# A change to a kernel

A Trainium2 kernel in raw Bass. Each change is traced through the code before it is run; then its result is given, and at the end why.

## The inputs

The reference program's inputs, by name, type and shape:

~~~text
x: float32 [8, 112, 256]
ctx_512: float32 [8, 375, 128]
L0_attn_Wih_q: float32 [1024, 256]
L0_attn_Whh_q: float32 [1024, 256]
L0_attn_b_q: float32 [1024]
L0_attn_Wih_k: float32 [1024, 256]
L0_attn_Whh_k: float32 [1024, 256]
L0_attn_b_k: float32 [1024]
L0_attn_Wq1: float32 [64, 256]
L0_attn_bq1: float32 [64]
L0_attn_Wq2: float32 [1024, 64]
L0_attn_bq2: float32 [1024]
L0_attn_Wk1: float32 [64, 256]
L0_attn_bk1: float32 [64]
L0_attn_Wk2: float32 [256, 64]
L0_attn_bk2: float32 [256]
L0_attn_Wv: float32 [256, 256]
L0_attn_bv: float32 [256]
L0_attn_Wo: float32 [256, 1024]
L0_xattn_Wq: float32 [256, 256]
L0_xattn_bq: float32 [256]
L0_xattn_Wk: float32 [128, 256]
L0_xattn_bk: float32 [256]
L0_xattn_Wv: float32 [128, 256]
L0_xattn_bv: float32 [256]
L0_ffn_w_gate: int32 [768, 256]
L0_ffn_w_up: int32 [768, 256]
L0_ffn_w_down: int32 [256, 768]
L1_attn_Wq: float32 [256, 256]
L1_attn_bq: float32 [256]
L1_attn_Wk: float32 [256, 256]
L1_attn_bk: float32 [256]
L1_attn_Wv: float32 [256, 256]
L1_attn_bv: float32 [256]
L1_attn_Wo: float32 [256, 256]
L1_attn_bo: float32 [256]
L1_xattn_Wq: float32 [256, 256]
L1_xattn_bq: float32 [256]
L1_xattn_Wk: float32 [128, 256]
L1_xattn_bk: float32 [256]
L1_xattn_Wv: float32 [128, 256]
L1_xattn_bv: float32 [256]
L1_xattn_Wo: float32 [256, 256]
L1_xattn_bo: float32 [256]
L1_ffn_gate_w: float32 [9, 256]
L1_ffn_dyn_gate_w: float32 [8, 128, 256]
L1_ffn_dyn_up_w: float32 [8, 128, 256]
L1_ffn_dyn_down_w: float32 [8, 256, 128]
L1_ffn_sh_gate_w: float32 [1, 512, 256]
L1_ffn_sh_up_w: float32 [1, 512, 256]
L1_ffn_sh_down_w: float32 [1, 256, 512]
L2_attn_Wq: float32 [256, 1024]
L2_attn_Wk: float32 [256, 512]
L2_attn_Wv: float32 [256, 512]
L2_attn_Wo: float32 [1024, 256]
L2_xattn_ln1_g: float32 [256]
L2_xattn_ln1_b: float32 [256]
L2_xattn_ln2_g: float32 [256]
L2_xattn_ln2_b: float32 [256]
L2_xattn_a1_wq: float32 [16, 256, 32]
L2_xattn_a1_wk: float32 [16, 256, 32]
L2_xattn_a1_wv: float32 [16, 256, 32]
L2_xattn_a1_li1_w: float32 [512, 256]
L2_xattn_a1_li1_b: float32 [256]
L2_xattn_a1_lnx_g: float32 [256]
L2_xattn_a1_lnx_b: float32 [256]
L2_xattn_a1_lny_g: float32 [256]
L2_xattn_a1_lny_b: float32 [256]
L2_xattn_a1_ln3_g: float32 [256]
L2_xattn_a1_ln3_b: float32 [256]
L2_xattn_a1_li2_w: float32 [256, 1024]
L2_xattn_a1_li2_b: float32 [1024]
L2_xattn_a1_li3_w: float32 [1024, 256]
L2_xattn_a1_li3_b: float32 [256]
L2_xattn_a2_wq: float32 [16, 256, 32]
L2_xattn_a2_wk: float32 [16, 128, 32]
L2_xattn_a2_wv: float32 [16, 128, 32]
L2_xattn_a2_li1_w: float32 [512, 256]
L2_xattn_a2_li1_b: float32 [256]
L2_xattn_a2_lnx_g: float32 [256]
L2_xattn_a2_lnx_b: float32 [256]
L2_xattn_a2_lny_g: float32 [128]
L2_xattn_a2_lny_b: float32 [128]
L2_xattn_a2_ln3_g: float32 [256]
L2_xattn_a2_ln3_b: float32 [256]
L2_xattn_a2_li2_w: float32 [256, 1024]
L2_xattn_a2_li2_b: float32 [1024]
L2_xattn_a2_li3_w: float32 [1024, 256]
L2_xattn_a2_li3_b: float32 [256]
L2_ffn_w1_w: float32 [1024, 256]
L2_ffn_w1_s: float32 [1024]
L2_ffn_w2_w: float32 [1024, 256]
L2_ffn_w2_s: float32 [1024]
L2_ffn_h1_w: float32 [1024, 1024]
L2_ffn_h1_s: float32 [1024]
L2_ffn_h2_w: float32 [1024, 1024]
L2_ffn_h2_s: float32 [1024]
L2_ffn_w3_w: float32 [256, 1024]
L2_ffn_w3_s: float32 [256]
L3_attn_Wp: float32 [256, 40]
L3_attn_bp: float32 [40]
L3_attn_Wv: float32 [256, 256]
L3_attn_Wo: float32 [256, 256]
L3_xattn_Wq: float32 [256, 256]
L3_xattn_Wkv: float32 [512, 128]
L3_xattn_Wo: float32 [256, 256]
L3_ffn_gate_w: float32 [1024, 256]
L3_ffn_up_w: float32 [1024, 256]
L3_ffn_down_w: float32 [256, 1024]
L3_ffn_s_in: float32 [1]
L3_ffn_s_in_down: float32 [1]
~~~

## The kernel

This version passes the check below. Parts that the changes do not touch are left out, as marked.

~~~python
import numpy as np
import concourse.bass as bass
import concourse.mybir as mybir
from concourse.alu_op_type import AluOpType as ALU
F32 = mybir.dt.float32
BF16 = mybir.dt.bfloat16
I32 = mybir.dt.int32
ACT = mybir.ActivationFunctionType
AX = mybir.AxisListType.X
P = 128
B, S, D = 8, 112, 256
T = B * S
KD = D // P
CK, CD = 375, 128
CC = 3
CR = CK // CC
HALF = B // 2
HT = HALF * S
EPS = 1e-5
MASKED = -1e30
CHUNKS = [(c * CR, CR) for c in range(CC)]
class Signal:
    def __init__(self, nc, stack, name, step=1):
        self.sem = stack.enter_context(nc.semaphore(name))
        self.step, self.sent, self.base = step, 0, 0
    def up(self):
        self.sent += self.step
        return self.sem, self.step
    def __call__(self, n):
        return self.sem, self.base + n * self.step
    def now(self):
        return self.sem, self.sent
    def count(self):
        return (self.sent - self.base) // self.step
class Signals:
    def __init__(self, nc, stack):
        self.every = []
        def new(name):
            self.every.append(Signal(nc, stack, name))
            return self.every[-1]
        self.stage_done = new("stage_done")
        self.vstep = new("vstep")
        self.gstep = new("gstep")
        self.astep = new("astep")
        self.stat_ready = new("stat_ready")
        self.rstd_ready = new("rstd_ready")
# ... lines 47 to 52 stand in the diff
        self.k_full = new("k_full")
        self.k_ready = new("k_ready")
        self.v_full = new("v_full")
        self.v_ready = new("v_ready")
        self.sc_full = new("sc_full")
        self.masked = new("masked")
        self.nmax_ready = new("nmax_ready")
        self.exp_done = new("exp_done")
        self.divided = new("divided")
        self.pt_full = new("pt_full")
        self.pt_ready = new("pt_ready")
        self.pt_v = new("pt_v")
        self.pt_a = new("pt_a")
        self.val_full = new("val_full")
        self.own_ready = new("own_ready")
        self.o_ready = new("o_ready")
        self.oT_full = new("oT_full")
        self.oT_ready = new("oT_ready")
        self.y_full = new("y_full")
        self.y_read = new("y_read")
        self.x_ready = new("x_ready")
        self.x3_ready = new("x3_ready")
        self.x3T_full = new("x3T_full")
        self.x3T_ready = new("x3T_ready")
        self.xm_ready = new("xm_ready")
        self.hid_full = new("hid_full")
        self.hid_ready = new("hid_ready")
        self.near_full = new("near_full")
        self.near_ready = new("near_ready")
        self.rot_ready = new("rot_ready")
        self.up_full = new("up_full")
        self.silu_ready = new("silu_ready")
        self.h_ready = new("h_ready")
        self.down_full = new("down_full")
        self.gates_full = new("gates_full")
        self.gates_sum = new("gates_sum")
        self.gates_in = new("gates_in")
        self.act_sig = new("act_sig")
        self.act_tanh = new("act_tanh")
        self.cell_ready = new("cell_ready")
        self.tc_ready = new("tc_ready")
        self.h_parts = new("h_parts")
        self.h_kept = new("h_kept")
        self.whh_a = new("whh_a")
        self.whh_g = new("whh_g")
        self.route_in = new("route_in")
        self.route_out = new("route_out")
        self.count_full = new("count_full")
        self.rows_ready = new("rows_ready")
        self.sel_ready = new("sel_ready")
        self.diff_ready = new("diff_ready")
        self.exps_ready = new("exps_ready")
        self.shared_u = new("shared_u")
        self.shared_h = new("shared_h")
        self.acc_ready = new("acc_ready")
        self.ctx_stat = new("ctx_stat")
        self.ctx_rstd = new("ctx_rstd")
        self.cn_ready = new("cn_ready")
        self.cT_full = new("cT_full")
        self.cT_ready = new("cT_ready")
        self.path_full = new("path_full")
        self.path_ready = new("path_ready")
        self.feat_ready = new("feat_ready")
        self.feat_full = new("feat_full")
        self.masked_g = new("masked_g")
        self.wq_ready = new("wq_ready")
        self.tp16_full = new("tp16_full")
        self.tp16_done = new("tp16_done")
        self.quant_ready = new("quant_ready")
        self.fn_ready = new("fn_ready")
        self.fT_full = new("fT_full")
        self.fT_ready = new("fT_ready")
        self.h_hi = new("h_hi")
        self.h_mid = new("h_mid")
        self.xw_in = new("xw_in")
        self.whh_scaled = new("whh_scaled")
        self.zeroed = new("zeroed")
        self.share_ready = new("share_ready")
        self.sums_ready = new("sums_ready")
        self.last_ready = new("last_ready")
# ... lines 133 to 147 left out
        self.mem, self.start, self.at, self.end = mem, start, start, start + words
# ... lines 149 to 175 left out
        self.nc, self.stack, self.ins, self.layouts, self.out = nc, stack, ins, layouts, out
# ... lines 177 to 180 left out
        ps = stack.enter_context(nc.psum_tensor("banks", [P, 8, 512], F32))
        self.mem, self.banks = mem, ps
        self.bank = lambda n, parts=P, cols=512: ps[0:parts, n, 0:cols]
# ... lines 184 to 190 left out
        self.A = Region(mem, whole.at, 22528)
# ... lines 192 to 206 left out
        self.at = {}
# ... lines 208 to 226 left out
        self.at[key] = n
# ... lines 228 to 260 left out
    SP, PE, A, V, G = nc.sync, nc.tensor, nc.scalar, nc.vector, nc.gpsimd
# ... lines 262 to 279 left out
def norm_half_rows(k, half, src, xn, before):
# ... lines 281 to 290 left out
    if before:
        V.wait_ge(*s.xT_full(2 * before))
# ... lines 293 to 295 left out
def norm_half_turned(k, xT, before, first=0):
    s, V = k.s, k.nc.vector
    for j in range(HALF // 2):
        V.wait_ge(*s.xT_full(2 * before + j + 1))
        V.tensor_copy(xT[:, :, 2 * j:2 * j + 2, :], k.bank(first + j, P, 2 * KD * S).rearrange(
            "p (j k s) -> p k j s", j=2, k=KD)).then_inc(*s.xT_ready.up())
# ... lines 302 to 314 left out
        ins = G.tensor_tensor(k.ahead, k.ahead, rows[0:S, n, :], op)
# ... lines 316 to 326 left out
def norm_half_pe(k, xn, before, first=0):
    s, PE = k.s, k.nc.tensor
    for j in range(HALF):
        if j % 2 == 0:
            k.fill(first + j // 2, s.xT_ready(2 * before + j // 2 + 1))
# ... lines 332 to 335 left out
        if j % 2:
            ins.then_inc(*s.xT_full.up())
class Attention:
# ... lines 339 to 424 left out
    def pe(self):
# ... lines 426 to 429 left out
        for step, b, i in self.order():
# ... lines 431 to 495 left out
            elif step == "xT":
# ... lines 497 to 499 left out
                bank = k.next_bank(("xT", b), s.xT_ready(b + 1))
                for t in range(KD):
                    ins = k.tp(k.bank(bank, P, KD * S)[:, t * S:(t + 1) * S], xn[:, t * P:(t + 1) * P])
                ins.then_inc(*s.xT_full.up())
            elif step == "q":
                PE.wait_ge(*s.xT_ready(b + 1))
# ... lines 506 to 531 left out
    def wait_keys(self, b):
        self.nc.tensor.wait_ge(*self.s.xT_ready(b + 1))
    def key_source(self):
        return [self.xT[:, j, :] for j in range(KD)]
    def act(self):
        k, s, A = self.k, self.s, self.nc.scalar
        H, Q, G, C, nk = self.H, self.Q, self.G, self.C, self.nk
        self.act_begin()
        for step, b, i in self.order():
            u = self.bufs[b % 2]
            if step == "scores" and self.wide:
# ... lines 543 to 546 left out
                A.activation(self.P_both[gi % 2][:, n % Q, :], k.bank((b * H + n) % 3, S, nk), ACT.Exp,
                             bias=u["nmax"][:, n:n + 1], scale=1.0,
                             accum_out=u["total"][:, n:n + 1]).then_inc(*s.exp_done.up())
            elif step == "weigh":
# ... lines 551 to 558 left out
                for h in range(Q):
                    A.activation(P_sb[:, h, :], src[:, h, :], ACT.Exp, bias=u["nmax"][:, n + h:n + h + 1], scale=1.0,
# ... lines 561 to 568 left out
            elif step == "k":
# ... lines 570 to 574 left out
                else:
                    for t in range(n):
                        ins = A.activation(kT[:, t0 + t, :], bk[:, t * nk:(t + 1) * nk], ACT.Identity,
                                           bias=self.k_bias[:, t0 + t:t0 + t + 1], scale=1.0)
                    ins.then_inc(*s.k_ready.up())
            else:
                self.act_more(step, b, i, u)
    def act_more(self, step, b, i, u):
        pass
    def dve(self):
# ... lines 585 to 587 left out
        for step, b, i in self.order():
# ... lines 589 to 609 left out
            elif step == "turn" and i[1] != 1:
                (g, c), gi = i, b * G + i[0]
                rows, PT_sb = self.chunks[c][1], self.PT_both[gi % 2]
                pt = k.bank(4 + c if self.wide else 4 + g % 2, rows, Q * S)
# ... lines 614 to 616 left out
                if self.keepT is not None:
                    V.tensor_tensor(PT_sb[0:rows, c, :].rearrange("p (h s) -> p h s", h=Q),
                                    pt.rearrange("p (h s) -> p h s", h=Q),
                                    self.keepT[0:rows, :].unsqueeze(1).broadcast_to([rows, Q, S]),
                                    ALU.mult).then_inc(*s.pt_v.up())
                else:
                    V.tensor_copy(PT_sb[0:rows, c, :], pt).then_inc(*s.pt_v.up())
# ... lines 624 to 677 left out
            elif step == "xT":
                V.wait_ge(*s.xT_full(b + 1))
# ... lines 680 to 694 left out
    def dve_query(self, b, u, ps):
# ... lines 696 to 699 left out
        if self.q_bias is None:
            V.tensor_scalar(q, ps, self.scale, None, ALU.mult).then_inc(*s.q_ready.up())
        else:
            V.scalar_tensor_tensor(out=q, in0=ps, scalar=self.scale,
# ... lines 704 to 731 left out
    def dve_turned(self, pt):
        self.nc.vector.tensor_copy(self.xT, pt).then_inc(*self.s.xT_ready.up())
# ... lines 734 to 737 left out
        for step, b, i in self.order():
# ... lines 739 to 756 left out
class Tiled(Attention):
# ... lines 758 to 760 left out
    def __init__(self, k):
        super().__init__(k)
# ... lines 763 to 780 left out
        for at, (b, g) in enumerate(groups):
# ... lines 782 to 809 left out
    def pe_more(self, step, b, i, u):
# ... lines 811 to 863 left out
        else:
            super().pe_more(step, b, i, u)
    def act_weigh(self, u, b, i, r):
        gi, n = 4 * b + i, self.head(i, r)
        self.nc.scalar.activation(self.P_both[gi % 2][:, r, :], self.k.bank(r, S, CK), ACT.Exp,
                                  bias=u["nmax"][:, 4 * i + r:4 * i + r + 1], scale=1.0,
                                  accum_out=u["total"][:, n:n + 1]).then_inc(*self.s.exp_done.up())
    def act_more(self, step, b, i, u):
        k, s, A = self.k, self.s, self.nc.scalar
        if step == "low":
            gi = 4 * b + i
            A.wait_ge(*s.nmax_ready(2 * gi + 1))
            if gi >= 2:
                A.wait_ge(*s.pt_full(CC * (gi - 1)))
            self.act_weigh(u, b, i, 0)
            self.act_weigh(u, b, i, 1)
        elif step == "high":
            A.wait_ge(*s.nmax_ready(2 * (4 * b + i) + 2))
            self.act_weigh(u, b, i, 2)
            self.act_weigh(u, b, i, 3)
        elif step == "turn4" and i[1] == 0:
            (g, c), gi = i, 4 * b + i[0]
            A.wait_ge(*s.pt_full(CC * gi + c + 1))
            if gi >= 2:
                A.wait_ge(*s.val_full(gi - 1))
            A.copy(self.PT_both[gi % 2][0:CR, c, :],
                   k.bank(k.at["turn", gi, c], CR, 4 * S)).then_inc(*s.pt_a.up())
        elif step == "inverse":
            A.wait_ge(*s.r_full(b + 1))
            if b:
                A.wait_ge(*s.oT_ready(b))
            A.copy(self.R.rearrange("p t s -> p (t s)"),
                   k.bank(k.at["inverse", b], P, self.tiles * S)).then_inc(*s.r_ready.up())
        else:
            super().act_more(step, b, i, u)
    def dve_more(self, step, b, i, u):
# ... lines 900 to 931 left out
        else:
            super().dve_more(step, b, i, u)
    def pool_more(self, step, b, i, u):
# ... lines 935 to 944 left out
        else:
            super().pool_more(step, b, i, u)
# ... lines 947 to 949 left out
    def dve_parity(self):
# ... lines 951 to 953 left out
        V.tensor_scalar(self.parity, self.parity, self.scale, None, ALU.mult).then_inc(*s.vstep.up())
# ... lines 955 to 960 left out
    def dve_query(self, b, u, ps):
        s, V = self.s, self.nc.vector
        if not self.par:
            return super().dve_query(b, u, ps)
# ... lines 965 to 972 left out
    def dve_value(self, u, i, rows, bk):
        s, V = self.s, self.nc.vector
        if not self.par:
            return super().dve_value(u, i, rows, bk)
# ... lines 977 to 996 left out
class TiledSelf(Tiled):
    nk = S
    keep = None
    def __init__(self, k):
        super().__init__(k)
# ... lines 1002 to 1038 left out
    def pe_more(self, step, b, i, u):
# ... lines 1040 to 1075 left out
        else:
            super().pe_more(step, b, i, u)
    def act_more(self, step, b, i, u):
        k, s, A = self.k, self.s, self.nc.scalar
        if step == "inverse":
            pass
        elif step == "weights":
            A.wait_ge(*s.nmax_ready(4 * b + i + 1))
            if b:
                A.wait_ge(*s.pt_full(4 * (b - 1) + i + 1))
            for g in range(4):
                n = self.head(g, i)
                A.activation(self.P_all[:, i, g, :], k.bank(i, S, 4 * S)[:, g * S:(g + 1) * S], ACT.Exp,
                             bias=u["nmax"][:, 4 * i + g:4 * i + g + 1], scale=1.0,
                             accum_out=u["total"][:, n:n + 1]).then_inc(*s.exp_done.up())
        elif step == "turned":
            if i:
                A.wait_ge(*s.pt_full(4 * b + i + 1))
                if b:
                    A.wait_ge(*s.val_full(b))
                A.copy(self.PT_all[:, i, :], k.bank(4 + i % 2, S, 4 * S)).then_inc(*s.pt_a.up())
        else:
            super().act_more(step, b, i, u)
    def dve_more(self, step, b, i, u):
# ... lines 1100 to 1123 left out
        else:
            super().dve_more(step, b, i, u)
    def pool_more(self, step, b, i, u):
# ... lines 1127 to 1131 left out
        else:
            super().pool_more(step, b, i, u)
DEPTH = 5
class Recurrence:
    GT = 8
    def __init__(self, k):
# ... lines 1138 to 1140 left out
        self.bias = k.load("l0a_bias", k.biases)
# ... lines 1142 to 1158 left out
        at = lambda first, n: flat[:, first - 3 * n * B:first + n * B].rearrange("p (s c) -> p s c", s=4)
# ... lines 1160 to 1166 left out
    def pe(self):
# ... lines 1168 to 1170 left out
        for half in range(2):
            PE.wait_ge(*s.xT_ready(2 * half + 2))
# ... lines 1173 to 1208 left out
    def act(self):
        k, s, A = self.k, self.s, self.nc.scalar
        A.wait_ge(*k.landed["l0a_whh"].now())
        for l in range(2):
            for at, n, scale in ((0, 4, 0.25), (4, 2, 0.5), (6, 2, 0.25)):
                blocks = self.raw[:, l, :, at * P:(at + n) * P]
                ins = A.activation(blocks, blocks, ACT.Copy, scale=scale)
# ... lines 1216 to 1225 left out
        for t in range(S):
            for l in range(2):
# ... lines 1228 to 1236 left out
                A.activation(self.tc[:, l], self.gates[:, l, 0], ACT.Tanh, scale=0.5).then_inc(*s.tc_ready.up())
# ... lines 1238 to 1265 left out
    def dve(self):
# ... lines 1267 to 1273 left out
        for half in range(2):
            for n in range(2 * GT):
# ... lines 1276 to 1279 left out
                V.tensor_scalar(dst, k.bank(at % 4, P, HT).rearrange("p (b t) -> p b t", b=HALF),
                                self.bias["b_lstm"][:, n:n + 1], 1.0 if g in (4, 5) else 0.5, ALU.add,
# ... lines 1282 to 1315 left out
class Causal(Attention):
# ... lines 1317 to 1322 left out
        self.P = [take(2, 4, S, parts=S) for _ in range(2)]
# ... lines 1324 to 1330 left out
        for step, b, i in self.order():
# ... lines 1332 to 1355 left out
    def act(self):
        k, s, A = self.k, self.s, self.nc.scalar
        for step, b, i in self.order():
            n = self.units * b + i
            if step == "exp":
                for h in range(2):
# ... lines 1362 to 1364 left out
                    for j in range(4):
                        at, weights = 4 * h + j, self.P[n % 2][:, h, j, :]
                        A.activation(weights, weights, ACT.Exp,
                                     bias=self.nmax[n % 2][:, at:at + 1], scale=1.0,
                                     accum_out=self.total[n % 2][:, at:at + 1]).then_inc(*s.exp_done.up())
            else:
                self.act_more(step, b, i)
# ... lines 1372 to 1374 left out
        for step, b, i in self.order():
# ... lines 1376 to 1404 left out
        for step, b, i in self.order():
# ... lines 1406 to 1416 left out
class L0Attn(Causal):
# ... lines 1418 to 1422 left out
    def __init__(self, k, lstm):
        super().__init__(k)
        self.w, self.bias, self.hs = lstm.w, lstm.bias, lstm.hs
# ... lines 1426 to 1484 left out
    def act_more(self, step, b, i):
        k, s, A = self.k, self.s, self.nc.scalar
        if step == "values":
            n = 2 * b + i
            A.wait_ge(*s.val_full(n + 1))
            if b >= 2:
                A.wait_ge(*s.y_full(b - 1))
            A.copy(self.oT[b % 2][:, 4 * i:4 * i + 4, :].rearrange("p t s -> p (t s)"),
                   k.bank(6 + n % 2, P, 4 * S)).then_inc(*s.oT_ready.up())
    def dve_begin(self):
        s, V = self.s, self.nc.vector
        V.tensor_scalar(self.bq2s, self.bias["bq2"], 0.125, None, ALU.mult).then_inc(*s.vstep.up())
        V.wait_ge(*s.vstep.now())
    def dve_more(self, step, b, i):
        k, s, V = self.k, self.s, self.nc.vector
        if step == "hid":
# ... lines 1501 to 1503 left out
            V.tensor_scalar(self.r1[:, i, :], k.bank(k.at["hid", b, i], P, S),
                            self.bias[("bq1", "bk1")[i]], 0.0, ALU.add, ALU.max).then_inc(*s.hid_ready.up())
# ... lines 1506 to 1514 left out
        elif step == "keys":
# ... lines 1516 to 1518 left out
            for h in range(2):
                V.tensor_tensor(self.kT[b % 2][:, 2 * h:2 * h + 2, :],
                                k.bank(k.at["keys", b, h], P, 2 * S).rearrange("p (t s) -> p t s", t=2),
                                self.bias["bk2"][:, 2 * h:2 * h + 2].unsqueeze(2).broadcast_to([P, 2, S]),
                                ALU.add).then_inc(*s.k_ready.up())
        elif step == "v":
# ... lines 1525 to 1527 left out
            V.tensor_tensor(self.v[b % 3], k.bank(k.at["v", b], S, D), self.bias["bv"][0:S, :],
# ... lines 1529 to 1536 left out
class CrossL0(Attention):
# ... lines 1538 to 1544 left out
        self.xn, self.xT, self.ctx = take(D, parts=S), two(KD, S), [take(CK) for _ in range(3)]
        self.q, self.kT, self.v = two(KD, S), two(KD, CK), [take(CC, D) for _ in range(3)]
        self.P, self.PT = two(CK, parts=S), take(CC, S)
# ... lines 1548 to 1570 left out
    def pe(self):
# ... lines 1572 to 1574 left out
        for step, b in self.order():
            xT, ctx = self.xT[b % 2], self.ctx[b % 3]
            if step == "xT":
                PE.wait_ge(*s.xn_ready(b + 1))
                bank = k.next_bank(("xT", b), s.xT_ready(b + 1))
                for t in range(KD):
                    ins = k.tp(k.bank(bank, P, KD * S)[:, t * S:(t + 1) * S], self.xn[:, t * P:(t + 1) * P])
                ins.then_inc(*s.xT_full.up())
# ... lines 1583 to 1594 left out
            elif step == "q":
                PE.wait_ge(*s.xT_ready(b + 1))
# ... lines 1597 to 1627 left out
    def act(self):
        k, s, A = self.k, self.s, self.nc.scalar
        A.wait_ge(*k.landed["l0x"].now())
        for step, b in self.order():
            if step == "xT":
                A.wait_ge(*s.xT_full(b + 1))
                if b >= 2:
                    A.wait_ge(*s.q_full(b - 1))
                A.copy(self.xT[b % 2].rearrange("p j s -> p (j s)"),
                       k.bank(k.at["xT", b], P, KD * S)).then_inc(*s.xT_ready.up())
# ... lines 1638 to 1641 left out
            elif step == "convert":
                A.wait_ge(*k.landed["l0f"].now())
                A.activation(*self.conversions[b], ACT.Copy, scale=1.0 / 127.0)
            elif step == "keys":
                if b >= 2:
                    A.wait_ge(*s.sc_full(b - 1))
                for t in range(KD):
                    A.wait_ge(*s.k_full(KD * b + t + 1))
                    A.activation(self.kT[b % 2][:, t, :], k.bank(k.at["keys", b, t], P, CK), ACT.Identity,
                                 bias=self.w["bk"][:, t:t + 1], scale=1.0).then_inc(*s.k_ready.up())
            elif step == "sc":
# ... lines 1653 to 1656 left out
                A.activation(self.P[b % 2], k.bank(b % 2, S, CK), ACT.Exp, bias=self.nmax[b % 2], scale=1.0,
                             accum_out=self.total[b % 2]).then_inc(*s.exp_done.up())
    def dve(self):
        k, s, V, w = self.k, self.s, self.nc.vector, self.w
        V.wait_ge(*k.landed["l0x"].now())
        for step, b in self.order():
            if step == "stats":
                self.dve_stats(k.x[:, b, :])
            elif step == "xn":
                if b:
                    V.wait_ge(*s.xT_full(b))
# ... lines 1668 to 1715 left out
        for step, b in self.order():
# ... lines 1717 to 1729 left out
class Cross(Tiled):
    hd = 16
    scale, k_pieces, qm = 0.25, KD, None
# ... lines 1733 to 1739 left out
    def __init__(self, k, pack):
        super().__init__(k)
# ... lines 1742 to 1744 left out
        self.xn, self.xT, self.ctx = take(D, parts=S), take(KD, S), take(2, CK)
# ... lines 1746 to 1765 left out
    def wait_keys(self, b):
        self.batch = b
        self.nc.tensor.wait_ge(*(self.k.ctx(b) if b else self.k.first_landed.now()))
    def key_source(self):
        return [self.ctx[:, self.batch % 2, :] if self.batch else self.k.first_ctx[:, 0:CK]]
class CrossL3(Cross):
    def __init__(self, k):
        super().__init__(k, "l3x")
        self.row_stats = Region(k.mem, k.small.at + 112, 16).take(16, parts=S)
    def order(self):
        for step in super().order():
# ... lines 1777 to 1782 left out
    def dve_more(self, step, b, i, u):
# ... lines 1784 to 1789 left out
        else:
            super().dve_more(step, b, i, u)
    def pool_more(self, step, b, i, u):
# ... lines 1793 to 1795 left out
        else:
            super().pool_more(step, b, i, u)
class L1Attn(TiledSelf):
    hd = 16
    scale, k_pieces, key_step, share, near, qm = 0.25, 1, 2, 0.6, True, None
# ... lines 1801 to 1806 left out
    def __init__(self, k):
        super().__init__(k)
        w = self.w = k.packs["l1a"]
        take = buffers(k.work, k.extra, k.extra_b)
        self.xn, self.xT = take(D, parts=S), take(KD, S)
# ... lines 1812 to 1825 left out
    def pe_more(self, step, b, i, u):
# ... lines 1827 to 1835 left out
        else:
            super().pe_more(step, b, i, u)
    def act_more(self, step, b, i, u):
        k, s, A = self.k, self.s, self.nc.scalar
        if step == "near":
            A.wait_ge(*s.near_full(b + 1))
            A.copy(u["near"].rearrange("p t s -> p (t s)"),
                   k.bank(k.at["near", b], P, KD * S)).then_inc(*s.near_ready.up())
        else:
            super().act_more(step, b, i, u)
    def pool_more(self, step, b, i, u):
# ... lines 1847 to 1851 left out
        else:
            super().pool_more(step, b, i, u)
class L2Attn(Causal):
# ... lines 1855 to 1857 left out
    def __init__(self, k):
        super().__init__(k)
        w = self.w = k.packs["l2a"]
        take = buffers(k.work, k.extra)
        self.xn, self.xT = take(D, parts=S), [take(KD, S) for _ in range(2)]
# ... lines 1863 to 1888 left out
    def pe_more(self, step, b, i):
        k, s, PE = self.k, self.s, self.nc.tensor
        xT = self.xT[b % 2]
        if step == "xT":
# ... lines 1893 to 1895 left out
            bank = k.next_bank(("xT", b), s.xT_ready(b + 1))
            for t in range(KD):
                ins = k.tp(k.bank(bank, P, KD * S)[:, t * S:(t + 1) * S], xn[:, t * P:(t + 1) * P])
            ins.then_inc(*s.xT_full.up())
        elif step == "rot":
            ww, c0 = ((self.w["wq"], 0), (self.w["wq"], 4), (self.w["wk"], 0))[i]
            PE.wait_ge(*s.xT_ready(b + 1))
# ... lines 1903 to 1908 left out
        elif step == "v":
            PE.wait_ge(*s.xT_ready(b + 1))
# ... lines 1911 to 1923 left out
    def act_more(self, step, b, i):
        k, s, A = self.k, self.s, self.nc.scalar
        if step == "turn":
            for h in range(2):
                A.wait_ge(*s.pt_full(2 * b + h + 1))
                if b:
                    A.wait_ge(*s.val_full(2 * (b - 1) + h + 1))
                self.copy_turned(A.copy, b, h).then_inc(*s.pt_ready.up())
        elif step == "values":
            for h in range(2):
                A.wait_ge(*s.val_full(2 * b + h + 1))
                if b:
                    A.wait_ge(*s.y_full(b))
                A.copy(self.oT[b % 2][:, 4 * h:4 * h + 4, :].rearrange("p t s -> p (t s)"),
                       k.bank(6 + h, P, 4 * S)).then_inc(*s.oT_ready.up())
        elif step == "v":
            A.wait_ge(*s.v_full(b + 1))
            if b >= 3:
                A.wait_ge(*s.val_full(2 * (b - 2)))
            A.copy(self.v[b % 3], k.bank(k.at["v", b], S, self.KV * P)).then_inc(*s.v_ready.up())
        elif step == "xT":
            A.wait_ge(*s.xT_full(b + 1))
            if b >= 2:
                A.wait_ge(*s.v_full(b - 1))
            A.copy(self.xT[b % 2].rearrange("p j s -> p (j s)"),
                   k.bank(k.at["xT", b], P, KD * S)).then_inc(*s.xT_ready.up())
    def dve_more(self, step, b, i):
# ... lines 1951 to 1959 left out
        elif step == "xn":
            if b:
                V.wait_ge(*s.xT_full(b))
# ... lines 1963 to 1978 left out
    def pool_more(self, step, b, i):
# ... lines 1980 to 1982 left out
        elif step == "ahead" and i == 1:
            G.wait_ge(*k.landed["l2x_rows"].now())
            G.wait_ge(*s.xT_full(1))
# ... lines 1986 to 1994 left out
class L2Block(Attention):
    H, hd = 16, 32
    scale, qm = float(np.float32(32) ** np.float32(-0.5)), None
# ... lines 1998 to 2014 left out
    def pe_more(self, step, b, i, u):
# ... lines 2016 to 2022 left out
        else:
            super().pe_more(step, b, i, u)
    def base(self, b):
        return self.xms[b % 3] if b else self.k.ahead
    def dve_stats(self, src):
        if src is not self.xo:
            self.nc.vector.wait_ge(*self.s.xm_ready(self.s.xl_ready.count()))
        super().dve_stats(src)
    def dve_finish(self, b, u, y):
        s, V = self.s, self.nc.vector
        V.wait_ge(*s.sh_ready(b + 1))
        if b:
            V.wait_ge(*s.x_ready(b))
        V.tensor_tensor(self.xo, y, self.shifted[b % 3], ALU.add).then_inc(*s.y_read.up())
        V.wait_ge(*s.y_read.now())
    def dve_scaled(self, dst, pt, gain, shift):
        V = self.nc.vector
        for j in range(KD):
            ins = V.tensor_scalar(dst[:, j, :], pt[:, j, :], self.f[:, gain + j:gain + j + 1],
                                  self.f[:, shift + j:shift + j + 1], ALU.mult, ALU.add)
        return ins
    def dve_more(self, step, b, i, u):
        k, s, V = self.k, self.s, self.nc.vector
        if step == "ln":
            self.dve_stats(self.entering(b))
        elif step == "xm" and b:
            if b >= 3:
                V.wait_ge(*s.x_ready(b - 2))
            self.dve_norm(self.entering(b), self.base(b)).then_inc(*s.xl_ready.up())
        elif step == "stats3":
            self.dve_stats(self.xo)
        elif step == "xn3":
            self.dve_norm(self.xo, self.xl).then_inc(*s.x3_ready.up())
        elif step == "xT3":
            V.wait_ge(*s.x3T_full(b + 1))
            pt = k.bank(k.at["xT3", b], P, KD * S).rearrange("p (k s) -> p k s", k=KD)
            self.dve_scaled(k.xnT[:, :, b, :], pt, self.ln3, self.ln3 + 2).then_inc(*s.x3T_ready.up())
        else:
            super().dve_more(step, b, i, u)
    def act_more(self, step, b, i, u):
        k, s, A = self.k, self.s, self.nc.scalar
        if step == "v" and i in self.v_by_act:
            rows, F = self.chunks[i][1], self.w_v.shape[2]
            A.wait_ge(*s.v_full(self.C * b + i + 1))
            A.copy(u["v"][0:rows, i, :], k.bank(k.at["v", b, i], rows, F)).then_inc(*s.v_ready.up())
        else:
            super().act_more(step, b, i, u)
    def dve_value(self, u, i, rows, bk):
        if i not in self.v_by_act:
            super().dve_value(u, i, rows, bk)
    def pool_more(self, step, b, i, u):
        s, G = self.s, self.nc.gpsimd
        if step == "xm":
            xm = self.base(b)
            if b:
                G.wait_ge(*s.xl_ready(b))
                G.tensor_tensor(xm, xm, self.row(self.ln), ALU.mult).then_inc(*s.gstep.up())
                G.wait_ge(*s.gstep.now())
                G.tensor_tensor(xm, xm, self.row(self.ln + 1), ALU.add).then_inc(*s.xm_ready.up())
                G.wait_ge(*s.xm_ready(b))
            G.tensor_tensor(self.shifted[b % 3], xm, self.row(self.lib), ALU.add).then_inc(*s.sh_ready.up())
        elif step == "y":
            G.wait_ge(*s.y_read(b + 1))
            G.tensor_tensor(self.k.acc[:, b, :], self.xo, self.base(b), ALU.add).then_inc(*s.x_ready.up())
        else:
            super().pool_more(step, b, i, u)
class L2Block1(L2Block, TiledSelf):
    k_pieces, key_step, v_by_act = 1, 4, (0,)
    lib, ln, ln3 = 4, 0, 8
    prologue = (("ln", 0, 1), ("xT", 0), ("xm", 0), ("xm", 0, 1), ("k", 0), ("q", 0), ("stats", 0, 1), ("xn", 0, 1))
    second = (("v", 0, 0), ("xT", 0, 1))
    plan = ((("k", 0, 1), ("xn3", 0, -1), ("ln", 0, 2)), (("q", 0, 1), ("xm", 0, 2)),
            (("v", 0, 1), ("xT3", 0, -1), ("stats", 0, 2)), (("xn", 0, 2),), (("xT", 0, 2), ("y", 0, 0), ("stats3", 0, 0)))
    tail = (("xn3", 0), ("xT3", 0))
    def __init__(self, k):
        self.keep = k.upper
        super().__init__(k)
        take = buffers(k.work, k.a_hi)
        k.acc = take(B, D, parts=S)
        k.after_acc = k.work.start + B * D
        self.xn, self.xT, self.yT, self.xo = take(D, parts=S), take(KD, S), take(KD, S), take(D, parts=S)
        self.oT, self.xl = take(4, S), take(D, parts=S)
        self.xms, self.shifted = [take(D, parts=S) for _ in range(3)], [take(D, parts=S) for _ in range(3)]
        self.take_self(take, [dict(q=take(4, S), kT=take(4, S), v=take(1, 512, parts=S)) for _ in range(2)])
        self.close_buffers(k, take)
        w = self.w
        self.w_q, self.w_k, self.w_v, self.w_out = w["a1_wq"], w["a1_wk"], w["a1_wv"], w["a1_li1"]
    def sp(self):
        fetch_first(self.k, "ctxN")
    def entering(self, b):
# ... lines 2113 to 2121 stand in the diff
    prologue = (("cstat", 0), ("cn", 0), ("xm", 0), ("xT", 0), ("q", 0), ("cT", 0), ("k", 0), ("k", 1))
    second = (("k", 2, 0), ("v", 0, 0), ("v", 1, 0), ("ln", 0, 1), ("xm", 0, 1), ("stats", 0, 1), ("xn", 0, 1))
    plan = ((("inverse", 0, -1), ("xT", 0, 1), ("cstat", 0, 1), ("v", 2, 0), ("cn", 0, 1)),
            (("k", 3, 0), ("ln", 0, 2), ("cT", 0, 1), ("y", 0, -1), ("xm", 0, 2)),
            (("q", 0, 1), ("k", 0, 1), ("stats3", 0, -1), ("k", 1, 1)),
            (("k", 2, 1), ("xn3", 0, -1), ("v", 0, 1), ("stats", 0, 2), ("xT3", 0, -1), ("v", 1, 1), ("xn", 0, 2)))
    epilogue = (("y", 0), ("stats3", 0), ("xn3", 0), ("xT3", 0))
    def __init__(self, k):
        super().__init__(k)
        take = buffers(Region(k.mem, k.after_acc, k.work.end - k.after_acc), k.a_hi, Region(k.mem, k.Bm.start, 8192))
        self.xn, self.xT, self.xo, self.xl = take(D, parts=S), take(KD, S), take(D, parts=S), take(D, parts=S)
        self.oT, self.ctx = take(4, S), take(CC, P)
        self.cn, self.cT, self.xms = take(CC, P), take(CK), [take(D, parts=S) for _ in range(3)]
        self.shifted = [take(D, parts=S) for _ in range(3)]
        self.take_tiled(take, [dict(q=take(4, S), kT=take(4, CK), v=take(CC, 512)) for _ in range(2)])
        self.cst = take(CC, 12)
        self.close_buffers(k, take)
        w = self.w
        self.w_q, self.w_k, self.w_v, self.w_out = w["a2_wq"], w["a2_wk"], w["a2_wv"], w["a2_li1"]
    def entering(self, b):
        return self.k.acc[:, b, :]
    def sp(self):
        k, s, SP = self.k, self.s, self.nc.sync
        for b in range(1, B):
            if b > 1:
                SP.wait_ge(*s.cn_ready(b))
            SP.dma_start(self.ctx[0:CR].rearrange("p c n -> p (c n)"), k.ins["ctxN"][b]).then_inc(*k.ctx.up())
    def rows_of(self, b):
        return self.ctx if b else self.k.first_ctx.rearrange("p (c n) -> p c n", c=CC)
    def dve_turned(self, pt):
        self.dve_scaled(self.xT, pt, 12, 14).then_inc(*self.s.xT_ready.up())
    def wait_keys(self, b):
        self.nc.tensor.wait_ge(*self.s.cT_ready(b + 1))
    def key_source(self):
        return [self.cT]
    def pe_more(self, step, b, i, u):
        k, s, PE = self.k, self.s, self.nc.tensor
        if step == "cT":
            PE.wait_ge(*s.cn_ready(b + 1))
            bank = k.next_bank(("cT", b), s.cT_ready(b + 1))
            for c in range(CC):
                ins = k.tp(k.bank(bank, P, CK)[:, c * CR:(c + 1) * CR], self.cn[0:CR, c, :])
            ins.then_inc(*s.cT_full.up())
        else:
            super().pe_more(step, b, i, u)
    def dve_more(self, step, b, i, u):
        k, s, V, cst, ctx = self.k, self.s, self.nc.vector, self.cst, self.rows_of(b)
        if step == "cstat":
            V.wait_ge(*(k.ctx(b) if b else k.first_landed.now()))
            for c in range(CC):
                ins = V.bn_stats(cst[0:CR, c, 0:6], ctx[0:CR, c, :])
            ins.then_inc(*s.vstep.up())
            V.wait_ge(*s.vstep.now())
            V.memset(cst[0:CR, 0, 10:11], 0.0)
            for c in range(CC):
                ins = V.bn_aggr(cst[0:CR, c, 6:8], cst[0:CR, c, 0:6])
            ins.then_inc(*s.vstep.up())
            V.wait_ge(*s.vstep.now())
            V.tensor_scalar(cst[0:CR, :, 8], cst[0:CR, :, 7], EPS, None, ALU.add).then_inc(*s.ctx_stat.up())
        elif step == "cT":
            V.wait_ge(*s.cT_full(b + 1))
            V.tensor_scalar(self.cT, k.bank(k.at["cT", b], P, CK), self.f[:, 20:21], self.f[:, 21:22],
                            ALU.mult, ALU.add).then_inc(*s.cT_ready.up())
        else:
            super().dve_more(step, b, i, u)
    def pool_more(self, step, b, i, u):
        s, G, cst = self.s, self.nc.gpsimd, self.cst
        if step == "cstat":
            G.wait_ge(*s.ctx_stat(b + 1))
            G.tensor_tensor(cst[0:CR, :, 9], cst[0:CR, :, 8], self.k.minus_half[0:CR, :].broadcast_to([CR, CC]),
                            ALU.pow).then_inc(*s.ctx_rstd.up())
        elif step == "cn":
            G.wait_ge(*s.ctx_rstd(b + 1))
            if b:
                G.wait_ge(*s.cT_full(b))
            for c in range(CC):
                ins = G.tensor_scalar(self.cn[0:CR, c, :], self.rows_of(b)[0:CR, c, :], cst[0:CR, c, 6:7], cst[0:CR, c, 9:10],
                                      ALU.subtract, ALU.mult)
            ins.then_inc(*s.cn_ready.up())
        else:
            super().pool_more(step, b, i, u)
class L3Attn(Attention):
# ... lines 2204 to 2211 left out
        self.xT = [take(KD, S) for _ in range(2)]
# ... lines 2213 to 2227 left out
    def pe(self):
# ... lines 2229 to 2231 left out
        for step, b in self.order():
            i = b % 2
            if step == "xT":
# ... lines 2235 to 2237 left out
                bank = k.next_bank(("xT", b), s.xT_ready(b + 1))
                for t in range(KD):
                    ins = k.tp(k.bank(bank, P, KD * S)[:, t * S:(t + 1) * S], xn[:, t * P:(t + 1) * P])
                ins.then_inc(*s.xT_full.up())
            elif step == "paths":
                PE.wait_ge(*s.xT_ready(b + 1))
# ... lines 2244 to 2290 left out
    def act(self):
        k, s, A = self.k, self.s, self.nc.scalar
        A.wait_ge(*k.landed["l3a"].now())
        for step, b in self.order():
            i = b % 2
            if step == "xT":
                A.wait_ge(*s.xT_full(b + 1))
                if b >= 2:
                    A.wait_ge(*s.v_full(b - 1))
                A.copy(self.xT[i].rearrange("p j s -> p (j s)"),
                       k.bank(k.at["xT", b], P, KD * S)).then_inc(*s.xT_ready.up())
            elif step == "paths":
# ... lines 2303 to 2305 left out
                A.activation(self.t[i].rearrange("p e h -> p (e h)"), k.bank(k.at["paths", b], S, self.H * DEPTH),
                             ACT.Tanh, bias=0.0, scale=0.5).then_inc(*s.path_ready.up())
            elif step == "feats":
# ... lines 2309 to 2313 left out
                A.activation(self.q[i].rearrange("p t s -> p (t s)"), bk, ACT.Copy, bias=0.0,
                             scale=self.w["coef"][:, 0:1]).then_inc(*s.q_ready.up())
            elif step == "scores":
# ... lines 2317 to 2319 left out
                A.activation(self.PT[i].rearrange("p r t s -> p r (t s)"), k.banks[0:S, 0:4, 0:KD * S], ACT.Exp,
                             bias=0.0, scale=1.0).then_inc(*s.exp_done.up())
    def dve(self):
        k, s, V = self.k, self.s, self.nc.vector
        for step, b in self.order():
# ... lines 2325 to 2327 left out
            elif step == "xn":
                if b >= 2:
                    V.wait_ge(*s.xT_full(b - 1))
# ... lines 2331 to 2360 left out
        for step, b in self.order():
# ... lines 2362 to 2382 left out
class Gated:
# ... lines 2384 to 2386 left out
    def gated_pe(self, i, xT, wg, wu):
        k, s, PE, n = self.k, self.s, self.nc.tensor, self.tiles
        flat = [xT[:, j].rearrange("p b s -> p (b s)") for j in range(KD)]
        if i:
            PE.wait_ge(*s.xT_ready(2))
# ... lines 2392 to 2399 left out
    def gated_act(self, i, scale=None):
        k, s, A, n = self.k, self.s, self.nc.scalar, self.tiles
        for t in range(n):
# ... lines 2403 to 2406 left out
            if scale is None:
                A.activation(self.g_sb[:, t % 2, :], k.bank(bk, P, HT), ACT.Silu).then_inc(*s.silu_ready.up())
            else:
                A.activation(self.g_sb[:, t % 2, :], k.bank(bk, P, HT), ACT.Silu,
                             scale=scale[:, t:t + 1]).then_inc(*s.silu_ready.up())
    def gated_dve(self, i, h, scale=None):
        k, s, V, n = self.k, self.s, self.nc.vector, self.tiles
        for t in range(n):
            bk, at = self.HALF_BANKS[t % 3], n * i + t
            V.wait_ge(*s.silu_ready(at + 1))
            if scale is None:
                V.tensor_tensor(h[:, t, :], self.g_sb[:, t % 2, :], k.bank(bk + 1, P, HT),
                                ALU.mult).then_inc(*s.h_ready.up())
            else:
                V.scalar_tensor_tensor(out=h[:, t, :], in0=k.bank(bk + 1, P, HT), scalar=scale[:, t:t + 1],
# ... lines 2422 to 2425 left out
        at = HALF * i + j
# ... lines 2427 to 2429 left out
class L0Ffn(Gated):
    tiles = 6
    def __init__(self, k):
        super().__init__(k)
# ... lines 2434 to 2492 left out
        self.tell(self.after().scalar_tensor_tensor(out=out, in0=a, scalar=scalar, in1=b, op0=op0, op1=op1), signal)
# ... lines 2494 to 2499 left out
class L1Ffn:
# ... lines 2501 to 2562 left out
    def pe_router(self, i):
        k, s, PE, E = self.k, self.s, self.nc.tensor, self.E
        norm_half_pe(k, self.xn, i)
        PE.wait_ge(*s.xT_ready(2 * i + 2))
# ... lines 2567 to 2591 left out
        s, A, E = self.s, self.nc.scalar, self.E
# ... lines 2593 to 2612 left out
        k, s, A, bank = self.k, self.s, self.nc.scalar, (2, 4)[n % 2]
# ... lines 2614 to 2723 left out
class GeluBlock:
# ... lines 2725 to 2753 left out
    def act(self):
        k, s, A = self.k, self.s, self.nc.scalar
        for i in range(2):
            if i:
                A.wait_ge(*s.down_full(HALF))
            for t in range(8):
                A.wait_ge(*s.up_full(8 * i + t + 1))
                A.activation(self.h[:, t, :], k.bank(t % 4, P, HT), ACT.Gelu, bias=self.b2[:, t:t + 1],
                             scale=1.0).then_inc(*s.h_ready.up())
# ... lines 2763 to 2780 left out
class L2Ffn(Gated):
    tiles = 8
    def __init__(self, k):
        super().__init__(k)
# ... lines 2785 to 2829 left out
    def act(self):
        k, s, A = self.k, self.s, self.nc.scalar
        A.wait_ge(*k.landed["l2f_scales"].now())
        for i in range(2):
            self.gated_act(i, self.sc["s1"])
            for n, (dst, sc) in enumerate(((self.h2, self.sc["h1s"]), (self.h1, self.sc["h2s"]))):
                for t in range(8):
                    A.wait_ge(*s.hid_full(16 * i + 8 * n + t + 1))
                    A.activation(dst[:, t, :], k.bank(self.dense_bank(t), P, HT), ACT.Gelu,
                                 scale=sc[:, t:t + 1]).then_inc(*s.hid_ready.up())
# ... lines 2840 to 2877 left out
def norm_row(k, b, st, after, signal, into=None, src=None):
# ... lines 2879 to 2971 left out
    def bank(self, n, name):
        it = self.tiles[name]
        return self.k.banks[:, 6 + n % 2, :].bitcast(BF16)[:, 0:it * P].rearrange("p (n r) -> p n r", n=it)
# ... lines 2975 to 2987 left out
        k, s, A = self.k, self.s, self.nc.scalar
# ... lines 2989 to 2992 left out
class L3Ffn:
# ... lines 2994 to 3005 left out
        self.xT = four_bit_rows(k)
# ... lines 3007 to 3010 left out
    def order(self):
# ... lines 3012 to 3025 left out
        for p in range(HALF):
            last = p == HALF - 1
            yield "scale", p
# ... lines 3029 to 3065 left out
    def dve(self):
# ... lines 3067 to 3069 left out
        for step, i in self.order():
# ... lines 3071 to 3089 left out
            elif step == "scale":
# ... lines 3091 to 3125 left out
    def pe(self):
        k, s, PE, wT = self.k, self.s, self.nc.tensor, self.wT
        PE.wait_ge(*s.wq_ready(1))
        for step, i in self.order():
            if step == "gate":
                half, j0 = divmod(i, HALF)
                PE.wait_ge(*s.xT_ready(half + 1))
# ... lines 3133 to 3138 left out
            elif step == "turn":
                kind, b = self.UNITS[i]
                if kind == "rows":
                    self.pe_turn(i, s.xT_ready(b + 1))
# ... lines 3143 to 3156 left out
    def act(self):
        k, s, A = self.k, self.s, self.nc.scalar
        A.wait_ge(*s.wq_ready(1))
        A.activation(self.sg[:, 0:1], self.minus, ACT.Silu)
        for step, i in self.order():
            if step == "powers":
                t = self.half(self.t, i)
                A.wait_ge(*s.pow_ready(i + 1))
                A.activation(t, t, ACT.Relu, bias=self.minus, scale=ROUND).then_inc(*s.step_ready.up())
            elif step == "gate":
# ... lines 3167 to 3169 left out
                A.activation(self.sg.rearrange("p (h n) -> p h n", h=2), k.banks[0:S, 0:2, :], ACT.Silu,
                             scale=self.inv[0:S, 0:1]).then_inc(*s.silu_ready.up())
            elif step == "turn":
                kind, b = self.UNITS[i]
                A.wait_ge(*s.tp16_full(i + 1))
                if kind == "rows":
                    A.copy(self.xT[:, b].rearrange("p k (b s) -> p b k s", b=HALF),
                           self.turned(4 + i % 2).rearrange("p (b k) s -> p b k s", b=HALF)).then_inc(*s.xT_ready.up())
# ... lines 3178 to 3294 left out
    both = lambda n: np.stack([inout(gates(f(f"L0_attn_{n}_q")).T), inout(gates(f(f"L0_attn_{n}_k")).T)], 1)
# ... lines 3296 to 3385 left out
    ins = {k: nc.dram_tensor(f"in_{k}", a.shape, mybir.dt.from_np(a.dtype), kind="ExternalInput").ap()
           for k, a in arrays.items()}
# ... lines 3388 to 3391 left out
~~~

## The check

Each version is built for the chip and then run in the instruction-level simulator with its race detector on. The run must end, and the outputs must be finite and agree with the reference within bounds. A version can fail by a data race, a semaphore race, a deadlock, NaN or inf, wrong values, a read of memory that it has not written, or a refusal by the build. The simulator fills memory that was never written with NaN and refuses most reads of bytes that still belong to an earlier tile.

## Change 1, to the kernel above

~~~diff
--- before.py
+++ after.py
@@ -47,6 +47,7 @@
         self.xn_ready = new("xn_ready")
         self.xT_full = new("xT_full")
         self.xT_ready = new("xT_ready")
+        self.yT_ready = new("yT_ready")
         self.q_full = new("q_full")
         self.q_ready = new("q_ready")
         self.qm_ready = new("qm_ready")
@@ -2113,9 +2114,22 @@
         return self.k.x[:, b, :]
     def key_source(self):
         return [self.yT[:, j, :] for j in range(KD)]
+    def wait_keys(self, b):
+        self.nc.tensor.wait_ge(*self.s.xT_ready(b + 1))
+        self.nc.tensor.wait_ge(*self.s.yT_ready(b + 1))
     def dve_turned(self, pt):
-        self.dve_scaled(self.xT, pt, 0, 2)
-        self.dve_scaled(self.yT, pt, 4, 6).then_inc(*self.s.xT_ready.up())
+        self.dve_scaled(self.xT, pt, 0, 2).then_inc(*self.s.xT_ready.up())
+    def act_more(self, step, b, i, u):
+        k, s, A = self.k, self.s, self.nc.scalar
+        if step == "xT":
+            A.wait_ge(*s.xT_ready(b + 1))
+            pt = k.bank(k.at["xT", b], P, KD * S).rearrange("p (k s) -> p k s", k=KD)
+            for j in range(KD):
+                ins = A.activation(self.yT[:, j, :], pt[:, j, :], ACT.Identity, bias=self.f[:, 6 + j:7 + j],
+                                   scale=self.f[:, 4 + j:5 + j])
+            ins.then_inc(*s.yT_ready.up())
+        else:
+            super().act_more(step, b, i, u)
 class L2Block2(L2Block, Tiled):
     k_pieces, v_by_act = 4, (0, 1, 2)
     lib, ln, ln3 = 6, 2, 16
~~~

### Trace

1. The hunks in order.
- Hunk 1: `Signals` gains `yT_ready`, one more semaphore, entered in `every` through `new`.
- Hunk 2a: `L2Block1.wait_keys` makes PE wait for `xT_ready(b + 1)` and `yT_ready(b + 1)`.
- Hunk 2b: `dve_turned` writes only `xT` (columns 0 to 3 of `f`) and raises `xT_ready` on its last instruction.
- Hunk 2c: a new `act_more` writes `yT` on ScalarE from PSUM bank `k.at["xT", b]`, using `f` columns 4 to 7, and raises `yT_ready`.

2. The arithmetic comes first. The removed call `self.dve_scaled(self.yT, pt, 4, 6)` used gain `f[:, 4 + j]` and shift `f[:, 6 + j]`, with multiply then add. The new call has `scale=self.f[:, 4 + j:5 + j]` and `bias=self.f[:, 6 + j:7 + j]`. For j=0 these are columns 4 and 6; for j=1, columns 5 and 7. The Trainium skill's ScalarE page gives `func(scale * in + bias)`, with both accepted as per-partition pointers. Identity of that is the same affine map. `pt` has the rearrangement that the DVE was given for xT3, [128, 2, 112], so `pt[:, j, :]` is 112 contiguous columns for a destination of 112.

3. Legality. ScalarE may read PSUM and write SBUF, and `[P, 1]` scale and bias are used elsewhere (`scale[:, t:t + 1]`, `self.k_bias[...]`). `yT` is taken in the same constructor as `xT`, as `take(KD, S)`; no space is added. Does a landed `f` reach ACT? ACT first waits `s.xT_ready(b + 1)`, raised by a DVE instruction that has itself read `f` columns 1 and 3. If `f` arrives as one pack, its arrival is ordered before ACT transitively.

4. Does the new step run at all? `Attention.act` walks `self.order()`, and its final branch is `self.act_more(step, b, i, u)`. `L2Block1.act_more` stands first in the method order; a step other than "xT" goes to `L2Block.act_more` and then `TiledSelf`. A base branch for "xT" in the omitted part of `act` is not visible. The printed base PE branch "xT" stores the bank under `("xT", b)`, the key ACT reads. `L0` and `L2Attn` ScalarE code reads the same sort of key, so the map is filled before ACT code is built.

5. Semaphore counts. There is one `xT` step per batch, for b = 0 to 7. `xT_ready` is raised once per step, still by one `up`, so `xT_ready(b + 1)` is 1, 2, ..., 8 over the base. `yT_ready` rises once per step, on the j=1 activation. PE waits for 1 before keys 0, 4 before keys 3, 8 before keys 7. Does the base stay right? Its entry in `every` gives it the same treatment as the others; no other class raises it. The increment on j=1 covers j=0, since the skill's PSUM page calls the ScalarE queue strict FIFO and the one engine retires the two activations through one pipeline. The same holds for the two `xT` writes on the DVE. Every increment of `yT_ready` comes from ACT, so no mix of engines can meet a wait. The total number of semaphores is not fully printed, but this is one beyond roughly ninety printed signals against the 256 on the core, of which some are reserved.

6. Is `yT` read before its write? The reader is PE through `key_source`. In the prologue PE meets `("xT", 0)`, `("k", 0)`, `("q", 0)`. The base class defines `wait_keys` beside `key_source` for the key step, whose body is omitted. With the override, keys 0 start after `yT_ready` 1. Should values also use `key_source`, `("v", 0, 0)` stands after `("k", 0)` on PE, and "v" of b+1 is in `plan[2]`, after "k" in `plan[0]`. The query uses `xT` and waits for `xT_ready(b + 1)`, which still follows both `xT` writes.

7. Is `yT` overwritten while an older batch is reading it? `yT` is single. ACT writes batch 1 after `xT_ready` 2, which DVE raises after `V.wait_ge(*s.xT_full(b + 1))`, with b=1. PE raises that with the transposes of batch 1, issued after `k` 0 and `v` 0. The skill states that matmuls complete in program order on PE, so keys and values 0 have read `yT`. For the middle trip, `xT` of batch 4 is in `plan[4]` of batch 2; `k` 3 and `v` 3 are in `plan[0]` and `plan[2]` of that same batch. The write-after-read is closed by `xT_full`.

8. The PSUM bank is the sharp place. PE claims it with `k.next_bank(("xT", b), s.xT_ready(b + 1))`, so the bank counts as free at `xT_ready`, which now comes before the ACT reads begin. Could PE refill it while ACT reads? The bodies of `next_bank` and of `TiledSelf.order` are omitted. In the prologue the next PE work after `("xT", 0)` is `("k", 0)`, whose matmuls come after the `yT_ready` wait whichever side of it the claim falls. From there PE cannot have passed without ACT having finished.

9. For later batches, `("xT", 0, 1)` ends `second` and `("k", 0, 1)` is in `plan[0]` of batch 0. Likewise `("xT", 0, 2)` in `plan[4]` of batch b is followed by `k` of the same batch in `plan[0]` of b+1. The plan entries between them are `y` and `stats3`; `y` has PE work as well as Pool and DVE work, and `stats3` is DVE and Pool work. Two of the core steps of the next batch use fixed banks: ACT reads `k.bank(i, S, 4 * S)` for weights, banks 0 to 3, and `k.bank(4 + i % 2, ...)` for turned, banks 4 and 5. The rotating claims would lie elsewhere. A single intervening claim would take another bank if the rotation has two, and the key claim then stands behind `yT_ready`. A race needs a full turn of the rotation before the key matmuls; no printed step supplies it, though the unseen core order leaves some doubt.

10. Do DVE and ACT meet in the bank? ACT waits for `xT_ready(b + 1)`, raised by the last DVE read of `pt`, so the two engines are ordered. The skill warns that even two reads collide; here they never overlap.

11. Deadlock. At step "xT" the chain is PE transposes, DVE scale, ACT scale; PE next blocks at the later "k". ACT, DVE and PE all walk the same `order()`. ACT waits for DVE at the same step, and PE waits for ACT from an earlier step. At b=7, `xT` 7 precedes `k` 7 likewise. No edge points to a later step, so no cycle appears.

12. Other classes: `L2Block2` derives from `L2Block` and `Tiled`, with its own `wait_keys` and `dve_turned`, and never touches `yT_ready`.

13. Weighing. The riskiest new access is the ACT read of the transpose bank after its release signal. It is held by `self.nc.tensor.wait_ge(*self.s.yT_ready(b + 1))`, which stops PE at the next key step before the bank rotation is seen to return. The remaining doubt is a claim sequence in the omitted core order; if it existed, the failure would be a data race. The forecast is a pass.

Verdict before the run: it passes the check (chance of passing: 77 in 100).

### Result

The version passed the check.

## Why change 1 passed

A near version failed with a data race:

~~~text
PsumBankConflict: PSUM bank conflict (core 0): DVE READ(banks) and the earlier Activation READ(banks) both use PSUM bank 6, partitions 0-31, and nothing orders them: the earlier instruction is Activation instruction #1833 and engine DVE is only synchronized with Activation instructions through #1831.
Prior Instruction I-28043 : ACT Activation out=[dt.float32@memory_set+48940:[[53100, 128], [1, 112]]] in=[dt.float32@banks_set+3184:[[4096, 128], [1, 112]], dt.float32@memory_set+6855:[[53100, 128], [1, 1]], dt.float32@memory_set+6853:[[53100, 128], [1, 1]], 0] func=ActivationFunctionType.Identity  update:S[yT_ready]++1
[cut]
~~~

From that version to this one:

~~~diff
--- before.py
+++ after.py
@@ -2123,5 +2123,5 @@
         k, s, A = self.k, self.s, self.nc.scalar
         if step == "xT":
-            A.wait_ge(*s.xT_full(b + 1))
+            A.wait_ge(*s.xT_ready(b + 1))
             pt = k.bank(k.at["xT", b], P, KD * S).rearrange("p (k s) -> p k s", k=KD)
             for j in range(KD):
~~~

The weakest place is the transpose bank, which two engines now read. `dve_turned` reads it on the DVE for `xT`; the new `act_more` reads the same `k.at["xT", b]` bank on ScalarE for `yT`. `A.wait_ge(*s.xT_ready(b + 1))` keeps them apart, because `dve_turned` raises `xT_ready` on the last of the instructions that read the bank.

The near version waited for `xT_full(b + 1)`, which says only that PE has filled the bank. Both engines could then start together. The message names PSUM bank 6, a DVE read and an earlier Activation read whose update is `S[yT_ready]++1`, thus the new code's last activation. Its input offset 3184 is 6 × 512 + 112, the j=1 half of `pt`, which starts at column 0 of bank 6. The DVE was synchronized only through #1831, not #1833. The DVE instruction is cut; it is likely the `xT` scaling of the same batch.

The deciding rule is on the Trainium skill's PSUM page and in the message alike: two engines must not touch one bank and quadrant at once, reads against reads included. In the kernel before the change, the DVE did both scalings in its own queue.

PE overwriting is a separate risk: `yT_ready(b + 1)` in `wait_keys` holds PE at the keys. Left-out lines hide the bank rotation before that point.

On a chip. No chip run of this version is shown, and a pass in the simulator leaves that open.

The trace in hindsight. The forecast was right. Step 10 decided it: it put the ACT read after the last DVE read through `xT_ready(b + 1)` and cited the warning that two reads collide, which is the near version's failure. The recount agrees: 92 signals are printed before the change, and keys 3 and `xT` 4 both fall in the plan of batch 2. Steps 8 and 9 rested on the left-out bodies of `next_bank` and `order`, and step 6 on the omitted key step. The pass settles, for the simulator, the doubts over bank reuse in step 9, an unseen base "xT" branch in step 4, and the arrival of `f` in step 3.

To carry over. When part of a PSUM evacuation moves to a second engine, check that one of the two readers is ordered after the other's completion and not only after the fill, since two engines' unordered reads of one bank and quadrant conflict. Then check which wait keeps PE from refilling the bank before the second reader ends.
